# A change to a kernel

A Trainium2 kernel in raw Bass. Each change is traced through the code before it is run; then its result is given, and at the end why.

## The inputs

From the reference program:

~~~python
kernel_name = 'mk_xattn_seq_d4_seqx_r4_0947b1'
~~~

The reference program's inputs, by name, type and shape:

~~~text
x: float32 [4, 512, 256]
ctx_1024: float32 [4, 512, 256]
mask_BxSxS_ik0: int32 [4, 512, 512]
mask_BxSxS2_if1: int32 [4, 512, 512]
mask_BxSxS2_ik0: int32 [4, 512, 512]
L0_xattn_Wq1: float32 [16, 256, 16]
L0_xattn_Wk1: float32 [16, 256, 16]
L0_xattn_Wv1: float32 [16, 256, 16]
L0_xattn_Wq2: float32 [16, 256, 16]
L0_xattn_Wk2: float32 [16, 256, 16]
L0_xattn_Wv2: float32 [16, 256, 16]
L0_xattn_ln1_g: float32 [256]
L0_xattn_ln1_b: float32 [256]
L0_xattn_ln2_g: float32 [256]
L0_xattn_ln2_b: float32 [256]
L0_xattn_ln3_g: float32 [256]
L0_xattn_ln3_b: float32 [256]
L0_xattn_fc1_w: float32 [256, 256]
L0_xattn_fc1_b: float32 [256]
L0_xattn_fc2_w: float32 [256, 256]
L0_xattn_fc2_b: float32 [256]
L1_xattn_norm1_w: float32 [256]
L1_xattn_norm2_w: float32 [256]
L1_xattn_norm3_w: float32 [256]
L1_xattn_sa_wq: float32 [256, 256]
L1_xattn_sa_wk: float32 [256, 256]
L1_xattn_sa_wv: float32 [256, 256]
L1_xattn_sa_wo: float32 [256, 256]
L1_xattn_ca_wq: float32 [256, 256]
L1_xattn_ca_wk: float32 [256, 256]
L1_xattn_ca_wv: float32 [256, 256]
L1_xattn_ca_wo: float32 [256, 256]
L1_xattn_gate_w: float32 [8, 256]
L1_xattn_exp_w1: float32 [8, 1024, 256]
L1_xattn_exp_w2: float32 [8, 256, 1024]
L1_xattn_sh_w1: float32 [1024, 256]
L1_xattn_sh_w2: float32 [256, 1024]
L2_xattn_sa_wq: float32 [256, 256]
L2_xattn_sa_bq: float32 [256]
L2_xattn_sa_wk: float32 [256, 256]
L2_xattn_sa_bk: float32 [256]
L2_xattn_sa_wv: float32 [256, 256]
L2_xattn_sa_bv: float32 [256]
L2_xattn_sa_wo: float32 [256, 256]
L2_xattn_sa_bo: float32 [256]
L2_xattn_ca_wq: float32 [256, 256]
L2_xattn_ca_bq: float32 [256]
L2_xattn_ca_wk: float32 [256, 256]
L2_xattn_ca_bk: float32 [256]
L2_xattn_ca_wv: float32 [256, 256]
L2_xattn_ca_bv: float32 [256]
L2_xattn_ca_wo: float32 [256, 256]
L2_xattn_ca_bo: float32 [256]
L2_xattn_ff_w1: float32 [256, 1024]
L2_xattn_ff_b1: float32 [1024]
L2_xattn_ff_w2: float32 [1024, 256]
L2_xattn_ff_b2: float32 [256]
L2_xattn_ln1_g: float32 [256]
L2_xattn_ln1_b: float32 [256]
L2_xattn_ln2_g: float32 [256]
L2_xattn_ln2_b: float32 [256]
L2_xattn_ln3_g: float32 [256]
L2_xattn_ln3_b: float32 [256]
L3_xattn_Wq: float32 [256, 256]
L3_xattn_bq: float32 [256]
L3_xattn_Wk: float32 [256, 256]
L3_xattn_bk: float32 [256]
L3_xattn_Wv: float32 [256, 256]
L3_xattn_bv: float32 [256]
L3_xattn_gamma: float32 [256]
L3_xattn_beta: float32 [256]
~~~

## The kernel

This version passes the check below. Parts that the changes do not touch are left out, as marked.

~~~python
from contextlib import ExitStack
import concourse.bass as bass
from concourse import mybir
F32 = mybir.dt.float32
F32R = mybir.dt.float32r
BF16 = mybir.dt.bfloat16
I32 = mybir.dt.int32
U32 = mybir.dt.uint32
ALU = mybir.AluOpType
ACT = mybir.ActivationFunctionType
AX = mybir.AxisListType
B, S, D = 4, 512, 256
P = 128
KB = D // P
QT = S // P
NT = B * QT
E, HID = 8, 4 * D
HB = HID // P
SLOTS = 512
G = SLOTS // P
GS = 2 * G
# ... lines 22 to 25 left out
ROW_HIGH, ROW_PEN, ROW_LOW = 3, 7, 35
class Stage:
    def __init__(self, name, dk=16, causal=False, mask=None, length=False, kv="self", rms=False,
                 wo=False, bias=False, ln=True, eps=1e-5):
        self.name, self.dk, self.causal, self.mask, self.length = name, dk, causal, mask, length
        self.kv, self.rms, self.wo, self.bias, self.ln, self.eps = kv, rms, wo, bias, ln, eps
        self.heads = D // dk
        self.slot = 2 * dk
        self.per_group = P // self.slot
# ... lines 35 to 44 left out
ATT = [
    Stage("L0 self", causal=True, length=True),
    Stage("L0 cross", length=True, kv="mctx"),
# ... lines 48 to 51 left out
    Stage("L3", dk=32, causal=True, kv="ctx", bias=True, eps=1e-6),
]
SL = 2 * P
TILES = (2 * NT * P + E * (SL - 1)) // SL
HALVES = 2 * TILES
class Feed:
    def __init__(self, hb):
        self.hb = hb
        self.width = hb * P * 2 * KB
        self.chunks = self.width // S
        self.blocks = QT * hb
# ... lines 63 to 69 stand in the diff
        total = self.start = 1 if unit == 1 else 0
        for st in ORDER:
            self.base[st] = total
            total += (per.get(st, 0) * B + (after or {}).get(st, 0)) * unit
        self.total = total
    def at(self, st, b, k):
        b, off = b if isinstance(b, tuple) else (b, 0)
        per = self.per.get(st, 0) * self.unit
        return b * per + (self.base[st] + off * per + k * self.unit)
class Tally:
    def __init__(self, sem, unit=1):
        self.sem, self.unit, self.count, self.value = sem, unit, 0, {}
    def mark(self, *key):
        self.count += self.unit
        self.value[key] = self.count
    def at(self, *key):
        return self.sem, self.value.get(key, 0)
# ... lines 87 to 92 left out
    for qt in range(QT):
# ... lines 94 to 131 left out
        for st in stages:
# ... lines 133 to 159 left out
def build(nc, io, ctx):
    def sb(name, shape, dt):
        return ctx.enter_context(nc.sbuf_tensor(name, shape, dt))
    def sem(name):
        return ctx.enter_context(nc.semaphore(name))
    def signal(name, unit=1, after=None, **per):
# ... lines 166 to 170 left out
        return Signal(sem(name), out, unit, after)
    def tally(name, unit=1):
        return Tally(sem(name), unit)
    att = {f"a{n}": s for n, s in enumerate(ATT)}
    X = sb("X", [P, NT, D], F32)
# ... lines 176 to 178 left out
    raw = sb("raw", [P, 2 * KB * HID], F32)
    wcolf = sb("wcolf", [P, HB], F32)
    wrowf = sb("wrowf", [P, 3, D], F32)
    y = sb("y", [P, 2, D], F32)
    xh = sb("xh", [P, 2, D], F32)
    junk = sb("junk", [P, D], F32)
    identf = sb("identf", [P, P], F32)
# ... lines 186 to 202 left out
    SB = [ctx.enter_context(nc.psum_tensor(f"scores{n}", [P, 2, S], F32)) for n in range(2)]
    RB = [ctx.enter_context(nc.psum_tensor(f"ring{n}", [P, S], F32)) for n in range(3)]
    OB = ctx.enter_context(nc.psum_tensor("outputs", [P, S], F32))
    RING = [SB[n // 2][:, n % 2, :] for n in range(4)]
    OUTS = [RB[0], RB[1], OB, RB[2]]
# ... lines 208 to 213 left out
    c_blank = sem("c_blank")
    c_fixed = sem("c_fixed")
    c_static = sem("c_static")
# ... lines 217 to 233 left out
    c_kv = tally("c_kv", 16)
# ... lines 235 to 249 left out
    def counted(name, f):
        return Signal(sem(name), {}, 1, {st: f(FEED[st]) for st in FEED})
    token_blocks = {st: QT * KB for st in FEED}
    c_raw = sem("c_raw")
    c_rawb = sem("c_rawb")
    c_turned = Signal(sem("c_turned"), {}, 1, token_blocks)
    c_thigh = Signal(sem("c_thigh"), {}, 1, token_blocks)
    c_tlow = Signal(sem("c_tlow"), {}, 1, token_blocks)
    c_whigh = counted("c_whigh", lambda f: f.chunks)
    c_wlow = counted("c_wlow", lambda f: f.chunks)
# ... lines 260 to 262 left out
    c_h = counted("c_h", lambda f: NT)
    c_hD = counted("c_hD", lambda f: NT)
# ... lines 265 to 299 left out
    m_sum = [sem(f"m_sum{b}") for b in range(B)]
# ... lines 301 to 306 left out
    def wait_x(eng, st, b):
        before = ORDER[ORDER.index(st) - 1]
        if st == "a0":
            eng.wait_ge(*((c_x0, 16) if type(b) is int and b == 0 else (c_x, 16)))
        elif before == "moe":
            eng.wait_ge(m_x, b + 1)
        elif before in FEED:
            eng.wait_ge(c_xout.sem, c_xout.at(before, b, QT))
        else:
            eng.wait_ge(*x_done[before, b, QT - 1])
# ... lines 317 to 329 left out
    def moments(dve, st, b, qt):
        r = qt % 2
        dve.drain()
        dve.bn_stats(bn[:, r, :], y[:, r, :])
        dve.drain()
        dve.bn_aggr(mv[:, r, :], bn[:, r, :]).then_inc(c_var.sem, 1)
    def centre(dve, st, b, qt):
        r = qt % 2
        dve.wait_ge(c_rstd.sem, c_rstd.at(st, b, qt + 1))
# ... lines 339 to 344 stand in the diff
            return
        hb = D // P if st == "f0" else HB
# ... lines 347 to 377 stand in the diff
        if masked:
            ints = sb("ints", [P, QT, D], F32)
            maski = ints[:, :, :].rearrange("p q d -> p (q d)").bitcast(I32).rearrange("p (q n) -> p q n", q=2)
# ... lines 381 to 384 left out
        if length:
            cn = ints
            tables = swapped[0:8, :].rearrange("p (t k n) -> p t k n", t=2, k=KB)
            pen, energy = tables[:, 0, :, :].bitcast(F32R), tables[:, 1, :, :]
            amax = sb("amax", [P, 2, QT], F32)
# ... lines 390 to 398 stand in the diff
            if kind == "S":
                for e in range(2):
                    ring["S", j, n, e] = len(turns)
                    turns.append((c_rD, ("S", j, n, e)))
            elif kind in RINGED:
                ring[kind, j, n] = len(turns)
                by = "D" if kind == "V" and att[units[j][0]].bias else RINGED[kind][n]
# ... lines 406 to 411 left out
        def fresh(j):
            m = j // 4
            return length and not att[units[m][0]].length and att[units[m - 1][0]].length
        def stack_transfers(j):
            return 9 if att[units[j // 4][0]].length or fresh(j) else 7
# ... lines 417 to 484 left out
        def _(sp):
            def weights(n):
                k = n % 2
                sp.dma_start(wt[:, k, :, :], io[f"w{n}"]).then_inc(c_w[k], 16)
                sp.dma_start(wcol[:, k, :], io[f"col{n}"]).then_inc(c_w[k], 16)
                sp.dma_start(wrow[:, k, :, :], io[f"row{n}"]).then_inc(c_w[k], 16)
            def same(src, count):
                return src.unsqueeze(1).to_broadcast([src.shape[0], count, src.shape[1]])
            def stack(j):
# ... lines 494 to 505 left out
                sp.dma_start(stacks[ROW_HIGH:P:32, 2 * u:2 * u + 2, 0, :].bitcast(F32),
                             same(fixed[0:4, 0, :], 2)).then_inc(done, 16)
# ... lines 508 to 517 left out
            def minimum_rows(j):
# ... lines 519 to 521 left out
                for t in range(2):
                    sp.dma_start(stacks[ROW_HIGH:P:32, 2 * u + t, 0, :].bitcast(F32),
                                 mrow[4 * t:4 * t + 4, j % 2, :].bitcast(F32)).then_inc(done, 16)
            if first:
                tokens = io["x"].rearrange("b (q p) d -> p (b q) d", p=P)
                sp.dma_start(X[:, 0:QT, :], tokens[:, 0:QT, :]).then_inc(c_x0, 16)
                sp.dma_start(identf[:, :], io["identf"]).then_inc(c_first, 16)
                weights(0)
                for dst, name in ((identb, "identb"), (causal, "causal"), (iota, "iota"), (gw, "gw"),
                                  (iota8, "iota8"), (norm3, "norm3")):
                    sp.dma_start(dst[(slice(None),) * len(dst.shape)], io[name]).then_inc(c_const, 16)
                sp.dma_start(X[:, QT:NT, :], tokens[:, QT:NT, :]).then_inc(c_x, 16)
                weights(1)
# ... lines 535 to 548 stand in the diff
                if kind == "mrows":
# ... lines 550 to 555 stand in the diff
                if kind == "cnld":
                    _, b, _, _ = stage_of(j)
                    sp.wait_ge(*c_ring.at("c", j - 1, 1))
                    sp.dma_start(cn[:, :, :], io["ctx"][b:b + 1, :, :]
                                 .rearrange("o (q p) d -> p (o q) d", p=P)).then_inc(c_cn.sem, 16)
                if kind == "maskld":
                    _, b, a, _ = stage_of(j)
# ... lines 563 to 565 left out
                    sp.dma_start(maski[:, :, :], io[f"mask{a.mask}"][b:b + 1, n * 2 * P:(n + 1) * 2 * P, :]
# ... lines 567 to 574 left out
                if kind == "wload":
                    st, b, _, _ = stage_of(j)
                    before = ORDER[ORDER.index(st) - 1]
                    sp.wait_ge(*x_done[f"a{int(st[1:]) - 1}", B - 1, QT - 1])
                    weights(int(st[1:]) + 1)
                if kind == "rawload":
                    st, _, _, _ = stage_of(j)
                    if st == "a0":
                        sp.wait_ge(m_cleared, 32)
                    if st == "a2":
                        sp.wait_ge(*c_rD.at("fy", base + 7, QT - 1))
                    load_feed(sp, RAW[st])
                if kind == "ln" and last and n == QT - 1:
                    _, b, _, _ = stage_of(j)
                    for t in range(QT):
                        sp.wait_ge(*c_done.at(j, t))
                    sp.dma_start(io["out"][b:b + 1, :, :].rearrange("o (q p) d -> p (o q) d", p=P),
                                 X[:, b * QT:(b + 1) * QT, :]).then_inc(c_out.sem, 16)
            if last:
                sp.wait_ge(c_out.sem, c_out.count)
        @block.gpsimd
        def _(pool):
            def scale(n):
                a, k = ATT[n], n % 2
                wait_weights(pool, n)
                wq = wt[:, k, :, WQ:WK]
                pool.tensor_scalar(wq, wq, -a.dk ** -0.5, None, ALU.mult)
                pool.tensor_scalar(wcol[:, k, 0:KB], wcol[:, k, 0:KB], -a.dk ** -0.5, None, ALU.mult)
                pool.drain()
                pool.sem_inc(c_ready, 1)
            if first:
                for s in (c_rstd, c_xout):
                    pool.sem_inc(s.sem, s.start)
                pool.memset(raw[:, :], 0.0).then_inc(m_zero, 1)
                for eps, column in eps_of.items():
# ... lines 610 to 624 stand in the diff
                pool.wait_ge(*c_hi.at("q", j, blk))
                pool.wait_ge(*c_rD.at("q", j, blk))
                pool.wait_ge(*c_ring.at("len", j - 1, blk))
                pool.tensor_tensor(qz[:, blk, :, :], parts[:, blk, 1::-1, 0:1].bitcast(F32).to_broadcast([P, 2, 32]),
# ... lines 629 to 653 left out
            for kind, j, n in work:
# ... lines 655 to 658 left out
                if kind == "wscale":
                    st, _, _, _ = stage_of(j)
                    scale(int(st[1:]) + 1)
                if kind == "tokens":
                    st, b, a, _ = stage_of(j)
                    tiles = X[:, b * QT:(b + 1) * QT, :]
                    if a.rms:
# ... lines 666 to 668 left out
                        pool.tensor_tensor(xs[:, :, :], tiles, tiles, ALU.mult).then_inc(c_squares.sem, 1)
# ... lines 670 to 674 left out
                if kind == "norms":
                    st, b, a, _ = stage_of(j)
# ... lines 677 to 687 left out
                if kind in ("ln", "fl"):
# ... lines 689 to 691 left out
                    gamma, beta = (wrow[:, k, 2, :], wrow[:, k, 3, :]) if kind == "ln" else (wrowf[:, 1, :], wrowf[:, 2, :])
                    if kind == "fl" and j == base + 4 and n == 0:
# ... lines 694 to 700 left out
                    pool.tensor_tensor(xh[:, r, :], xh[:, r, :], gamma, ALU.mult)
                    pool.drain()
                    pool.tensor_tensor(tile(b, n), xh[:, r, :], beta, ALU.add).then_inc(c_done.sem, 1)
        @block.tensor
# ... lines 705 to 710 stand in the diff
            def key_scores(j, h):
                m, u = divmod(j, 4)
                _, _, a, _ = stage_of(m)
                kb, p = divmod(h, couples)
# ... lines 715 to 718 left out
                for e in range(2):
                    rows, g = a.place(u, 2 * p + e)
                    last = pe.matmul(scores_bank(j, h)[:, e, q0:S], K[rows, g, kb * P:(kb + 1) * P],
                                     Q[rows, g, q0:S], start=True, stop=not (a.causal or a.mask is not None))
                if not (a.causal or a.mask is not None):
                    last.then_inc(c_st.sem, 1)
            def key_penalties(j, h):
                m, u = divmod(j, 4)
                _, _, a, _ = stage_of(m)
                kb, _ = divmod(h, couples)
# ... lines 729 to 743 left out
            def query_scores(j, n):
                m, u = divmod(j, 4)
                _, _, a, _ = stage_of(m)
# ... lines 747 to 763 left out
            def outputs(j, kb):
                m, u = divmod(j, 4)
                _, _, a, _ = stage_of(m)
                q0 = a.since(kb)
                pe.wait_ge(*c_exp.at(j, (kb + 1) * couples - 1))
                if kb == 0:
                    pe.wait_ge(*c_oT.at(j - 1))
                    if u == 0:
                        given = c_rD if a.bias else c_rA
                        pe.wait_ge(*given.at("V", m, 1))
# ... lines 774 to 782 left out
            for kind, j, n in work:
# ... lines 784 to 817 left out
                if kind in ("q", "k"):
# ... lines 819 to 822 left out
                    if n == 0 and kind == "k" and a.kv == "ctx":
                        pe.wait_ge(*c_kv.at(j))
# ... lines 825 to 858 left out
                if kind == "fh":
                    if n == 0:
                        pe.wait_ge(c_raw, 16)
# ... lines 862 to 888 left out
        def _(act):
# ... lines 890 to 892 left out
            for kind, j, n in work:
                if kind == "exp":
                    m, u = divmod(j, 4)
                    _, _, a, _ = stage_of(m)
# ... lines 897 to 899 left out
                    if p == 0:
                        act.wait_ge(*c_pv.at(*divmod(4 * j + kb - 2, 4)))
                    act.activation(probT[:, kb % 2, 2 * p:2 * p + 2, q0:S], scores_bank(j, n)[:, :, q0:S], ACT.Exp,
                                   bias=0.0, scale=-1.0).then_inc(c_exp.sem, 1)
# ... lines 904 to 909 left out
                if kind == "m":
                    act.wait_ge(*c_ring.at("m", j, 0))
                    act.wait_ge(*c_mrows[j % 2].at(j - 2))
                    act.activation(mrow[:, j % 2, :], bank("m", j, 0)[0:8, :], ACT.Copy).then_inc(c_rA.sem, 1)
                if kind == "len":
                    act.wait_ge(*c_ring.at("len", j, n))
                    act.wait_ge(*c_pen.at(j - 1, n))
                    act.activation(energy[:, n, :], bank("len", j, n)[0:8, :], ACT.Copy).then_inc(c_rA.sem, 1)
                if kind == "fx" and n == 0:
                    act.wait_ge(*c_ring.at("fx", j, 0))
                    act.activation(x2T[:, 0, :], bank("fx", j, 0)[:, :], ACT.Copy).then_inc(c_rA.sem, 1)
# ... lines 921 to 929 left out
                if kind == "x" and n == 0:
                    act.wait_ge(*c_ring.at("x", j, 0))
                    if a.rms:
                        act.wait_ge(c_ready, int(st[1:]) + 1)
                        act.activation(xT[:, 0, :], bank("x", j, 0)[:, :], ACT.Identity, bias=0.0,
                                       scale=wcol[:, k, 4:5]).then_inc(c_rA.sem, 1)
                    else:
                        act.activation(xT[:, 0, :], bank("x", j, 0)[:, :], ACT.Copy).then_inc(c_rA.sem, 1)
                if kind == "c" and n == 0:
                    act.wait_ge(*c_ring.at("c", j, 0))
                    act.activation(kvT[:, 0, :], bank("c", j, 0)[:, :], ACT.Copy).then_inc(c_rA.sem, 1)
                if kind in ("q", "k"):
# ... lines 942 to 948 left out
                    act.activation(parts[:, n, high[kind], :], bank(kind, j, n)[:, :], ACT.Identity,
                                   bias=wcol[:, k, col:col + 1], scale=1.0).then_inc(c_hi.sem, 1)
                if kind == "V" and not a.bias:
                    if j == base and n == 0:
                        act.wait_ge(c_blank, number + 1)
                    act.wait_ge(*c_ring.at("V", j, n))
# ... lines 955 to 958 left out
                if kind == "mT":
                    act.wait_ge(*c_ring.at("mT", j, n))
                    act.activation(maskT[:, j % 2, n, :], bank("mT", j, n)[:, :], ACT.Copy).then_inc(c_rA.sem, 1)
                if kind == "ot":
                    act.wait_ge(*c_ring.at("ot", j, n))
                    act.wait_ge(*c_ring.at("y", j, n - 2))
                    act.activation(oTn[:, n % 2, :, :].rearrange("p k n -> p (k n)"), bank("ot", j, n)[:, 0:D],
                                   ACT.Copy).then_inc(c_rA.sem, 1)
        @block.vector
        def _(dve):
# ... lines 969 to 983 left out
            for kind, j, n in work:
                if kind == "S":
                    m, u = divmod(j, 4)
                    _, _, a, _ = stage_of(m)
# ... lines 988 to 1001 left out
                if kind == "split":
# ... lines 1003 to 1007 left out
                    dve.scalar_tensor_tensor(out=mx[:, j % 2, :, 1:8:apart], in0=negm[:, j % 3, :, :], scalar=-1.0,
                                             in1=mx[:, j % 2, :, 0:8:apart].bitcast(F32), op0=ALU.mult,
                                             op1=ALU.subtract).then_inc(c_split.sem, 1)
# ... lines 1011 to 1034 left out
                if kind == "c" and n == 1:
                    dve.wait_ge(*c_ring.at("c", j, 1))
                    dve.tensor_copy(kvT[:, 1, :], bank("c", j, 1)[:, :]).then_inc(c_rD.sem, 1)
                if kind in ("q", "k"):
# ... lines 1039 to 1042 left out
                    dve.scalar_tensor_tensor(
                        out=parts[:, n, low[kind], :], in0=bank(kind, j, n)[:, :],
                        scalar=wcol[:, k, col:col + 1], in1=parts[:, n, high[kind], :].bitcast(F32),
                        op0=ALU.add, op1=ALU.subtract).then_inc(c_rD.sem, 1)
                if kind == "V" and a.bias:
                    if j == base and n == 0:
                        dve.wait_ge(c_blank, number + 1)
                    dve.wait_ge(*c_ring.at("V", j, n))
                    dve.tensor_tensor(V[:, j % 2, 2 * n:2 * n + 2, :].rearrange("p t (h s) -> p t h s", s=slot)
# ... lines 1052 to 1054 left out
                                      .to_broadcast([P, 2, heads, a.dk]), ALU.add).then_inc(c_rD.sem, 1)
                if kind == "on":
# ... lines 1057 to 1068 left out
                    else:
                        dve.tensor_tensor(given, view[:, :, 0:a.dk], share, ALU.mult).then_inc(c_rD.sem, 1)
# ... lines 1071 to 1074 left out
                if kind == "y":
# ... lines 1076 to 1079 left out
                    else:
                        dve.tensor_tensor(junk[:, :], out, wrow[:, k, 1, :], ALU.add).then_inc(c_rD.sem, 1)
# ... lines 1082 to 1084 left out
                if kind == "fx" and n == 1:
                    dve.wait_ge(*c_ring.at("fx", j, 1))
                    dve.tensor_copy(x2T[:, 1, :], bank("fx", j, 1)[:, :]).then_inc(c_rD.sem, 1)
                if kind == "fy":
# ... lines 1089 to 1091 left out
                    dve.tensor_tensor(junk[:, :], bank("fy", j, n)[:, 0:D], wrowf[:, 0, :], ALU.add)\
                        .then_inc(c_rD.sem, 1)
                    dve.drain()
                    dve.scalar_tensor_tensor(out=y[:, n % 2, :], in0=junk[:, :],
# ... lines 1096 to 1098 left out
                if kind in ("ln", "fl"):
                    r = n % 2
                    key = (j,) if kind == "ln" else ("f0", j)
                    dve.wait_ge(*c_root.at(*key, n))
# ... lines 1103 to 1109 stand in the diff
            return mem.enter_context(nc.sbuf_tensor(f"{name}_{st}", shape, dt))
        tokens = sb("tokens", [P, 2, KB, B * S], F32R)
# ... lines 1112 to 1118 stand in the diff
        def w2(part, n):
            c = KB * f.hb * P + n * D
# ... lines 1121 to 1129 stand in the diff
                    deviation(pool, st, n // QT, n % QT, 1e-5)
                if n >= 1:
# ... lines 1132 to 1155 stand in the diff
                            last = pe.matmul(bank, w1(a, kb, n), tokens[:, c, kb, unit * S:(unit + 1) * S],
                                             start=(kb == 0 and (a, c) == PARTS[0]),
                                             stop=(kb == KB - 1 and (a, c) == PARTS[-1]))
                    last.then_inc(c_hid.sem, 1)
# ... lines 1160 to 1169 stand in the diff
                                             stop=(n == f.hb - 1 and (a, c) == PARTS[-1]))
                        if n == f.hb - 1:
                            last.then_inc(c_h.sem, 1)
# ... lines 1173 to 1187 stand in the diff
                act.wait_ge(c_low.sem, c_low.at(st, 0, max(m - 1, 0)))
                for dst in (hidden[:, m % 4, 0, :], whole[:, m % 2, :]):
                    last = act.activation(dst, RING[m % 4], ACT.Relu, bias=wcolf[:, n:n + 1], scale=1.0)
# ... lines 1191 to 1230 stand in the diff
        UNITS = QT * HB
        SHARED = UNITS
        STEPS = SHARED + 4 * TILES
        def sb(name, shape, dt):
            return mem.enter_context(nc.sbuf_tensor(f"{name}_moe", shape, dt))
        tokens = sb("tokens", [P, 2, KB, B * S], F32R)
        weights = sb("weights", [P, 2, 2, W], F32R)
        whole = sb("whole", [P, 2, S], F32)
        hidden = sb("hidden", [P, 4, 2, S], F32R)
        area = sb("area", [P, NT * D], F32)
        rowsT = sb("rowsT", [P, 2, 2, KB, SL], F32R)
        gwp = sb("gwp", [P, KB, 2, E], F32R)
        topi = sb("topi", [P, NT, E], U32)
        gap = sb("gap", [P, 2, NT], F32)
        gate = sb("gate", [P, 2, NT], F32)
        token_no = sb("token_no", [P, NT], F32)
# ... lines 1247 to 1268 left out
        block = mem.enter_context(nc.Block())
        OHW = 2 * HALVES + P
        GATHERED, SCALED = 2 * QT * D, 3 * QT * D
        def xs(b):
# ... lines 1273 to 1303 left out
        def _(sp):
            for b in range(B):
                sp.wait_ge(m_xs, b + 1)
                sp.dma_start(spread_rows[b * QT * P:(b + 1) * QT * P, :].rearrange("(q p) d -> p q d", p=P), xs(b))\
                    .then_inc(m_store, 16)
            sp.wait_ge(m_tiles, 1)
            for i in range(TILES):
                e = sp.value_load(expert_i[0:1, i:i + 1], min_val=0, max_val=E)
                for c in range(4):
                    sp.wait_ge(m_wlow, 4 * i + c + 1)
                    sp.dma_start(raw[:, quarter(c)], io["moew"][bass.ds(e, 1), :, quarter(c)]
                                 .rearrange("o p n -> (o p) n")).then_inc(m_raw[c], 16)
            sp.wait_ge(m_scatter, 32 * TILES)
            for b in range(B):
                sp.dma_start(xs(b), total[b * QT * P:(b + 1) * QT * P, :].rearrange("(q p) d -> p q d", p=P))\
                    .then_inc(m_sum[b], 16)
        @block.gpsimd
        def _(pool):
# ... lines 1322 to 1368 left out
        def _(pe):
# ... lines 1370 to 1381 left out
            def first_layer(s):
# ... lines 1383 to 1392 left out
                if i < 0:
                    unit, n = divmod(q, HB)
# ... lines 1395 to 1408 left out
            def second_layer(s):
                i, q = step(s)
                pe.wait_ge(m_low, s + 1)
                if i < 0:
                    unit, n = divmod(q, HB)
                    for t in range(QT):
                        if n == 0 and unit:
                            pe.wait_ge(m_added, (unit - 1) * QT + t + 1)
# ... lines 1417 to 1454 left out
            def inverses(k):
                pe.wait_ge(m_onehot, k + 1)
                _, _, lane, pair = onehot(k)
# ... lines 1458 to 1489 left out
        def _(act):
# ... lines 1491 to 1497 left out
            def scale_out(i):
# ... lines 1499 to 1501 left out
                for j in range(2):
                    last = act.activation(scaled(i, j), tile_out(i, j), ACT.Identity, bias=0.0,
                                          scale=slot_gate[:, 2 * i + j:2 * i + j + 1])
# ... lines 1505 to 1508 left out
            for j in range(QT * KB):
# ... lines 1510 to 1516 left out
                act.activation(tokens[:, 0, kb, b * S:(b + 1) * S], RING[j % 4], ACT.Identity, bias=0.0,
                               scale=norm3[:, kb:kb + 1]).then_inc(m_thigh, 1)
            act.wait_ge(m_gap, 1)
            act.activation(gap[:, 1, :], gap[:, 0, :], ACT.Exp).then_inc(m_gate, 1)
            for s in range(STEPS):
# ... lines 1522 to 1528 left out
                if 0 <= nxt < TILES:
                    whigh(nxt, at)
                    if at == ROWS_AT:
                        act.wait_ge(m_rows, nxt + 1)
                        for kb in range(KB):
                            act.activation(rowsT[:, nxt % 2, 0, kb, :], TURN[:, kb * SL:(kb + 1) * SL], ACT.Identity,
                                           bias=0.0, scale=norm3[:, kb:kb + 1]).then_inc(m_rowhigh, 1)
# ... lines 1536 to 1539 left out
        def _(dve):
# ... lines 1541 to 1553 left out
            def add(unit):
                for t in range(QT):
                    n = unit * QT + t
                    dve.wait_ge(m_unit, n + 1)
                    dve.tensor_tensor(X[:, n, :], unit_out(t), X[:, n, :], ALU.add).then_inc(m_added, 1)
            def best():
# ... lines 1560 to 1568 left out
                dve.tensor_tensor(gap[:, 0, :], top[:, :, 1], top[:, :, 0], ALU.subtract).then_inc(m_gap, 1)
# ... lines 1570 to 1629 left out
            def onehots(k):
                c, n = divmod(k * QT, NT)
                number, weight, lane, _ = onehot(k)
# ... lines 1633 to 1685 left out
            wait_x(dve, "moe", B - 1)
# ... lines 1687 to 1700 left out
            for s in range(STEPS):
                dve.wait_ge(m_high, s + 1)
                dve.tensor_tensor(hidden[:, s % 4, 1, :], whole[:, s % 2, :],
                                  hidden[:, s % 4, 0, :].bitcast(F32), ALU.subtract).then_inc(m_low, 1)
                nxt, at = divmod(s - SHARED + 4, 4)
                if 0 <= nxt < TILES:
                    wlow(nxt, at)
                    if at == ROWS_AT:
                        dve.wait_ge(m_rowhigh, (nxt + 1) * KB)
                        for kb in range(KB):
                            dve.scalar_tensor_tensor(
                                out=rowsT[:, nxt % 2, 1, kb, :], in0=TURN[:, kb * SL:(kb + 1) * SL],
                                scalar=norm3[:, kb:kb + 1], in1=rowsT[:, nxt % 2, 0, kb, :].bitcast(F32),
                                op0=ALU.mult, op1=ALU.subtract).then_inc(m_rowlow, 1)
# ... lines 1715 to 1717 left out
                if u >= 0 and u % HB == 0 and u // HB < QT:
                    add(u // HB)
            for b in range(B):
# ... lines 1721 to 1734 stand in the diff
    import concourse.bacc as bacc
    from concourse.bass_utils import run_bass_kernel_spmd
    v = {name: np.asarray(a) for name, a in inputs.items()}
    def rows(w):
        return w.reshape(-1, P, w.shape[-1]).transpose(1, 0, 2)
# ... lines 1740 to 1766 left out
    for st, w1, b1, w2, b2, g, be in (
            ("f0", v[L0 + "fc1_w"].T, v[L0 + "fc1_b"], v[L0 + "fc2_w"].T, v[L0 + "fc2_b"],
             v[L0 + "ln3_g"], v[L0 + "ln3_b"]),
            ("f2", v[L2 + "ff_w1"], v[L2 + "ff_b1"], v[L2 + "ff_w2"], v[L2 + "ff_b2"],
             v[L2 + "ln3_g"], v[L2 + "ln3_b"])):
# ... lines 1772 to 1787 left out
    for dk in (16, 32):
# ... lines 1789 to 1793 left out
    io = {name: nc.dram_tensor(f"in_{name}", a.shape, mybir.dt.from_np(a.dtype), kind="ExternalInput").ap()
          for name, a in arrays.items()}
    io["out"] = nc.dram_tensor("out", (B, S, D), F32, kind="ExternalOutput").ap()
# ... lines 1797 to 1800 left out
~~~

## The check

Each version is built for the chip and then run in the instruction-level simulator with its race detector on. The run must end, and the outputs must be finite and agree with the reference within bounds. A version can fail by a data race, a semaphore race, a deadlock, NaN or inf, wrong values, a read of memory that it has not written, or a refusal by the build. The simulator fills memory that was never written with NaN and refuses most reads of bytes that still belong to an earlier tile. The race detector takes semaphore waits and drains, with what follows from them, as order. Queue order serves between TensorE's matmuls and transposes, except in the row-tile case below; on another engine it does not order a compute instruction's write after an earlier compute instruction's read, whatever the distance. It also counts as data races, when nothing orders them, two engines on one PSUM bank and 32-partition quadrant, reads included; two matmuls from different row tiles of one tiling mode into one bank and quadrant; and two Pool instructions in which different Q7 cores both read or both write the same 16 partitions, the cores being counted from each operand's start partition. A wait on an engine's compute instruction covers its earlier compute instructions. Most reads of SBUF or PSUM bytes last written under another tensor's name are refused, padding included.

## Change 1, to the kernel above

~~~diff
--- before.py
+++ after.py
@@ -63,7 +63,7 @@
         self.ahead = 2
 FEED = {"f2": Feed(HB)}
 ORDER = ["a0", "a1", "f0", "a2", "a3", "moe", "a4", "a5", "f2", "a6"]
-BLOCKS = [["a0", "a1", "a2", "a3"], ["moe"], ["a4", "a5"], ["f2"], ["a6"]]
+BLOCKS = [["a0", "a1", "a2", "a3"], ["moe"], ["a4", "a5"], ["f2", "a6"]]
 class Signal:
     def __init__(self, sem, per, unit=1, after=None):
         self.sem, self.per, self.unit, self.base = sem, per, unit, {}
@@ -339,6 +339,11 @@
         dve.wait_ge(c_xout.sem, c_xout.at(st, b, max(qt - 1, 0)))
         dve.tensor_scalar(xh[:, r, :], y[:, r, :], mv[:, r, 0:1], rstd[:, r, :], ALU.subtract,
                           ALU.mult).then_inc(c_xh.sem, 1)
+    def blank_values(pool, V, a):
+        pool.memset(V[:, :, :, :], 0.0)
+        pool.drain()
+        pool.memset(V[:, :, :, :].rearrange("p n t (h s) -> p (n t h) s", s=a.slot)[:, :, a.dk:a.dk + 1], 1.0)\
+            .then_inc(c_blank, 1)
     def load_feed(sp, st):
         if st == "moe":
             sp.dma_start(raw[:, :], io["moew"][E:E + 1, :, :].rearrange("o p n -> (o p) n")).then_inc(c_raw, 16)
@@ -347,31 +352,38 @@
         sp.dma_start(wcolf[:, 0:hb], io[f"{st}col"]).then_inc(c_rawb, 16)
         sp.dma_start(wrowf[:, :, :], io[f"{st}row"]).then_inc(c_rawb, 16)
         sp.dma_start(raw[:, 0:hb * P * 2 * KB], io[f"{st}w"]).then_inc(c_raw, 16)
-    def attention_block(mem, stages):
+    held = {}
+    def attention_block(mem, stages, block=None, kept=None):
         def sb(name, shape, dt):
             return mem.enter_context(nc.sbuf_tensor(f"{name}_{stages[0]}", shape, dt))
-        base = sum(B * len(s) for s in BLOCKS[:BLOCKS.index(stages)] if s[0][0] == "a")
+        def hold(name, shape, dt):
+            if name not in held:
+                held[name] = (kept or mem).enter_context(nc.sbuf_tensor(f"{name}_{stages[0]}", shape, dt))
+            return held[name]
+        follows = block is not None
+        base = B * int(stages[0][1:])
         units = {base + n: unit for n, unit in enumerate((st, b) for st in stages for b in range(B))}
         a0 = att[stages[0]]
         heads, slot, group, couples, halves = a0.heads, a0.slot, a0.per_group, a0.couples, a0.halves
         first, last = stages[0] == ORDER[0], stages[-1] == ORDER[-1]
         length = any(att[st].length for st in stages)
         masked = any(att[st].mask is not None for st in stages)
-        number = sum(s[0][0] == "a" for s in BLOCKS[:BLOCKS.index(stages)])
-        xs = sb("xs", [P, QT, D], F32)
+        number = {"a0": 0, "a4": 1, "a6": 2}[stages[0]]
+        kvT = hold("kvT", [P, KB, S], F32)
+        stacks = hold("stacks", [P, GS, 2, S], F32R)
+        narrow = hold("narrow", [64, 2, S], F32R)
+        V = hold("V", [P, 2, QT, SLOTS], F32)
+        if not follows:
+            xs = sb("xs", [P, QT, D], F32)
         xT = sb("xT", [P, KB, S], F32)
-        kvT = sb("kvT", [P, KB, S], F32)
         parts = sb("parts", [P, KB, 4, S], F32R)
+        probT = sb("probT", [P, 2, a0.per_group, S], F32)
+        oT = sb("oT", [P, G, S], F32)
         high, low = {"q": 1, "k": 2}, {"q": 0, "k": 3}
-        stacks = sb("stacks", [P, GS, 2, S], F32R)
         Q, K = stacks[:, :, 0, :], stacks[:, :, 1, :]
-        narrow = sb("narrow", [64, 2, S], F32R)
         mrow, fixed = narrow[0:8, :, :], narrow[32:64, :, :].bitcast(F32)
         negm = sb("negm", [P, 3, QT, group], F32)
         mx = sb("mx", [P, 2, QT, 32], F32R)
-        V = sb("V", [P, 2, QT, SLOTS], F32)
-        probT = sb("probT", [P, 2, group, S], F32)
-        oT = sb("oT", [P, G, S], F32)
         o = sb("o", [P, 2, D], F32)
         oTn = sb("oTn", [P, 2, KB, P], F32)
         rinv = sb("rinv", [P, heads, 1], F32)
@@ -390,9 +402,11 @@
             qz = sb("qz", [P, KB, 2, 32], F32R)
             iota = sb("iota", [16, S], F32)
             lens = sb("lens", [8, KB, 4], F32)
-        x2T = xs[:, :, :].rearrange("p q d -> p (q d)").rearrange("p (k n) -> p k n", k=KB)
-        hT = [o[:, :, :].rearrange("p r d -> p (r d)"), oTn[:, :, :, :].rearrange("p r k n -> p (r k n)")]
-        block = mem.enter_context(nc.Block())
+        if masked:
+            x2T = xs[:, :, :].rearrange("p q d -> p (q d)").rearrange("p (k n) -> p k n", k=KB)
+            hT = [o[:, :, :].rearrange("p r d -> p (r d)"), oTn[:, :, :, :].rearrange("p r k n -> p (r k n)")]
+        if not follows:
+            block = mem.enter_context(nc.Block())
         work = list(schedule(stages, base))
         ring, turns = {}, []
         for kind, j, n in work:
@@ -535,14 +549,16 @@
                 sp.wait_ge(m_zero, 1)
                 sp.dma_start(total[0:NT * P, :].rearrange("(p n) d -> p (n d)", p=P), raw[:, :]).then_inc(m_cleared, 16)
                 sp.dma_start(total[NT * P:(NT + 2) * P, :].rearrange("(p n) d -> p (n d)", p=P), raw[:, 0:2 * D])                    .then_inc(m_cleared, 16)
-            sp.wait_ge(c_fixed, number + 1)
-            sp.dma_start(stacks[ROW_HIGH:P:4, :, :, :].rearrange("p g a n -> p (g a) n").bitcast(F32),
-                         same(fixed[0:32, 0, :], 2 * GS)).then_inc(c_static, 16)
-            sp.wait_ge(c_static, 48 * number + 16)
-            sp.dma_start(stacks[ROW_HIGH:P:32, :, 1, :].bitcast(F32), same(fixed[0:4, 1, :], GS)).then_inc(c_static, 16)
-            sp.dma_start(stacks[ROW_PEN:P:64, :, 0, :].bitcast(F32),
-                         same(fixed[0:2, 1 if length else 0, :], GS)).then_inc(c_static, 16)
-            sp.wait_ge(c_static, 48 * (number + 1))
+            if not follows:
+                sp.wait_ge(c_fixed, number + 1)
+                sp.dma_start(stacks[ROW_HIGH:P:4, :, :, :].rearrange("p g a n -> p (g a) n").bitcast(F32),
+                             same(fixed[0:32, 0, :], 2 * GS)).then_inc(c_static, 16)
+                sp.wait_ge(c_static, 48 * number + 16)
+                sp.dma_start(stacks[ROW_HIGH:P:32, :, 1, :].bitcast(F32), same(fixed[0:4, 1, :], GS))\
+                    .then_inc(c_static, 16)
+                sp.dma_start(stacks[ROW_PEN:P:64, :, 0, :].bitcast(F32),
+                             same(fixed[0:2, 1 if length else 0, :], GS)).then_inc(c_static, 16)
+                sp.wait_ge(c_static, 48 * (number + 1))
             for kind, j, n in work:
                 if kind == "stack":
                     stack(j)
@@ -550,6 +566,8 @@
                     minimum_rows(j)
                 if kind == "kvld":
                     _, b, _, _ = stage_of(j)
+                    if follows and j == base:
+                        continue
                     sp.wait_ge(*c_ring.at("V", j - 1, 1))
                     sp.dma_start(kvT[:, :, :], io["ctxT"][b:b + 1, :, :, :]
                                  .rearrange("o p k n -> (o p) k n")).then_inc(c_kv.sem, 16)
@@ -610,15 +628,13 @@
                     pool.memset(column, eps)
                 pool.memset(minus_half[:, :], -0.5)
                 pool.drain()
-            pool.memset(fixed[:, 0, :], 0.0)
-            pool.memset(fixed[:, 1, :], 1.0).then_inc(c_fixed, 1)
-            pool.drain()
-            if first:
-                scale(0)
-            pool.memset(V[:, :, :, :], 0.0)
-            pool.drain()
-            pool.memset(V[:, :, :, :].rearrange("p n t (h s) -> p (n t h) s", s=slot)[:, :, a0.dk:a0.dk + 1], 1.0)\
-                .then_inc(c_blank, 1)
+            if not follows:
+                pool.memset(fixed[:, 0, :], 0.0)
+                pool.memset(fixed[:, 1, :], 1.0).then_inc(c_fixed, 1)
+                pool.drain()
+                if first:
+                    scale(0)
+                blank_values(pool, V, a0)
             def first_query(j, blk):
                 if j == 0 and blk == 0:
                     pool.wait_ge(c_selz, 1)
@@ -705,6 +721,8 @@
         def _(pe):
             def bank_free(*key):
                 n = ring[key]
+                if n < 3 and follows:
+                    pe.wait_ge(c_hD.sem, c_hD.at("f2", 0, NT - QT + (1, 2, 4)[n]))
                 if n >= 3:
                     given, before = turns[n - 3]
                     pe.wait_ge(*given.at(*before))
@@ -1103,7 +1121,7 @@
                     dve.wait_ge(*c_done.at(*key, n - 2))
                     dve.tensor_scalar(xh[:, r, :], y[:, r, :], mv[:, r, 0:1], rstd[:, r, :], ALU.subtract,
                                       ALU.mult).then_inc(c_centred.sem, 1)
-    def feed_block(mem, stages):
+    def feed_block(mem, stages, block):
         st = stages[0]
         f = FEED[st]
         def sb(name, shape, dt):
@@ -1112,7 +1130,10 @@
         weights = sb("weights", [P, 2, 2 * KB * HID], F32R)
         whole = sb("whole", [P, 2, S], F32)
         hidden = sb("hidden", [P, 4, 2, S], F32R)
-        block = mem.enter_context(nc.Block())
+        evicted = raw[:, 0:QT * D].rearrange("p (t d) -> p t d", d=D)
+        def turned(j):
+            return RING[j % 4] if j < 2 or j >= 6 else OUTS[j - 2][:, :]
+        order = [0, 1, 6, 7, 2, 3, 4, 5]
         def w1(part, kb, n):
             c = kb * f.hb * P + n * P
             return weights[:, part, c:c + P]
@@ -1121,9 +1142,16 @@
             return weights[:, part, c:c + D]
         def chunk(q):
             return slice(q * S, (q + 1) * S)
+        def split_at(n):
+            return range(0, f.chunks // 2) if n == 1 else range(f.chunks // 2 + n - 4, f.chunks // 2 + n - 3) if n >= 4 else ()
         landed = 48
+        @block.sync
+        def _(sp):
+            sp.dma_start(held["kvT"][:, :, :], io["ctxT"][0:1, :, :, :].rearrange("o p k n -> (o p) k n"))\
+                .then_inc(c_kv.sem, 16)
         @block.gpsimd
         def _(pool):
+            blank_values(pool, held["V"], att["a6"])
             pool.wait_ge(c_rawb, 64)
             for n in range(NT + 1):
                 if n < NT:
@@ -1132,24 +1160,22 @@
                     gain(pool, st, (n - 1) // QT, (n - 1) % QT, wrowf[:, 1, :], wrowf[:, 2, :])
         @block.tensor
         def _(pe):
-            for b in range(B):
-                for kb in range(KB):
-                    j = b * KB + kb
-                    if j == 0:
-                        wait_x(pe, st, B - 1)
-                    if j >= 4:
-                        pe.wait_ge(c_tlow.sem, c_tlow.at(st, 0, j - 3))
-                    for qt in range(QT):
-                        last = pe.transpose(RING[j % 4][:, qt * P:(qt + 1) * P],
-                                            X[:, b * QT + qt, kb * P:(kb + 1) * P], identf[:, :])
-                    last.then_inc(c_turned.sem, 1)
-            pe.wait_ge(c_tlow.sem, c_tlow.at(st, 0, QT * KB))
+            for j in order:
+                b, kb = divmod(j, KB)
+                wait_x(pe, st, b)
+                for qt in range(QT):
+                    last = pe.transpose(turned(j)[:, qt * P:(qt + 1) * P], X[:, b * QT + qt, kb * P:(kb + 1) * P],
+                                        identf[:, :])
+                last.then_inc(c_turned.sem, 1)
             for m in range(f.blocks + f.ahead):
                 if m < f.blocks:
                     unit, n = m // f.hb, m % f.hb
                     bank = RING[m % 4]
                     if m == 0:
-                        pe.wait_ge(c_wlow.sem, c_wlow.at(st, 0, f.chunks))
+                        pe.wait_ge(c_tlow.sem, c_tlow.at(st, 0, 2))
+                        pe.wait_ge(c_wlow.sem, c_wlow.at(st, 0, f.chunks // 2))
+                    if m == 2:
+                        pe.wait_ge(c_tlow.sem, c_tlow.at(st, 0, 4))
                     pe.wait_ge(c_high.sem, c_high.at(st, 0, max(m - 3, 0)))
                     for kb in range(KB):
                         for a, c in PARTS:
@@ -1160,10 +1186,13 @@
                 i = m - f.ahead
                 if i >= 0:
                     unit, n = i // f.hb, i % f.hb
+                    if i == 0:
+                        pe.wait_ge(c_tlow.sem, c_tlow.at(st, 0, QT * KB))
+                        pe.wait_ge(c_wlow.sem, c_wlow.at(st, 0, f.chunks))
                     pe.wait_ge(c_low.sem, c_low.at(st, 0, i + 1))
                     for t in range(QT):
-                        if n == 0:
-                            pe.wait_ge(c_hD.sem, c_hD.at(st, 0, max(unit - 1, 0) * QT + (t + 1 if unit else 0)))
+                        if n == 0 and unit >= 1:
+                            pe.wait_ge(c_hD.sem, c_hD.at(st, 0, (unit - 1) * QT + t + 1))
                         for a, c in PARTS:
                             last = pe.matmul(OUTS[t][:, 0:D], hidden[:, i % 4, a, t * P:(t + 1) * P],
                                              w2(c, n), start=(n == 0 and (a, c) == PARTS[0]),
@@ -1173,15 +1202,13 @@
         @block.scalar
         def _(act):
             act.wait_ge(c_rawb, 64)
-            wait_x(act, st, B - 1)
-            for j in range(QT * KB):
+            act.wait_ge(c_raw, landed)
+            for n, j in enumerate(order):
                 b, kb = j // KB, j % KB
-                if j == 0:
-                    act.wait_ge(c_raw, landed)
-                if j < f.chunks:
-                    act.activation(weights[:, 0, chunk(j)], raw[:, chunk(j)], ACT.Copy).then_inc(c_whigh.sem, 1)
-                act.wait_ge(c_turned.sem, c_turned.at(st, 0, j + 1))
-                act.activation(tokens[:, 0, kb, b * S:(b + 1) * S], RING[j % 4], ACT.Copy).then_inc(c_thigh.sem, 1)
+                act.wait_ge(c_turned.sem, c_turned.at(st, 0, n + 1))
+                act.activation(tokens[:, 0, kb, b * S:(b + 1) * S], turned(j), ACT.Copy).then_inc(c_thigh.sem, 1)
+                for q in split_at(n):
+                    act.activation(weights[:, 0, chunk(q)], raw[:, chunk(q)], ACT.Copy).then_inc(c_whigh.sem, 1)
             for m in range(f.blocks):
                 n = m % f.hb
                 act.wait_ge(c_hid.sem, c_hid.at(st, 0, m + 1))
@@ -1191,40 +1218,43 @@
                 last.then_inc(c_high.sem, 1)
         @block.vector
         def _(dve):
-            def add(unit):
+            def evict(unit):
                 for t in range(QT):
-                    n = unit * QT + t
                     dve.wait_ge(c_h.sem, c_h.at(st, 0, unit * QT + t + 1))
-                    dve.tensor_tensor(junk[:, :], OUTS[t][:, 0:D], wrowf[:, 0, :], ALU.add).then_inc(c_hD.sem, 1)
-                    dve.drain()
-                    dve.tensor_tensor(y[:, t % 2, :], junk[:, :], X[:, n, :], ALU.add)
-                    moments(dve, st, unit, t)
-                    if n >= 1:
-                        centre(dve, st, (n - 1) // QT, (n - 1) % QT)
-                if unit == QT - 1:
-                    centre(dve, st, unit, QT - 1)
+                    dve.tensor_tensor(evicted[:, t, :], OUTS[t][:, 0:D], wrowf[:, 0, :], ALU.add).then_inc(c_hD.sem, 1)
+            def add(unit, t):
+                n = unit * QT + t
+                dve.drain()
+                dve.tensor_tensor(y[:, t % 2, :], evicted[:, t, :], X[:, n, :], ALU.add)
+                moments(dve, st, unit, t)
+                if n >= 1:
+                    centre(dve, st, (n - 1) // QT, (n - 1) % QT)
             dve.wait_ge(c_rawb, 64)
-            wait_x(dve, st, B - 1)
-            for j in range(QT * KB):
+            for n, j in enumerate(order):
                 b, kb = j // KB, j % KB
-                dve.wait_ge(c_thigh.sem, c_thigh.at(st, 0, j + 1))
+                dve.wait_ge(c_thigh.sem, c_thigh.at(st, 0, n + 1))
                 dve.scalar_tensor_tensor(
-                    out=tokens[:, 1, kb, b * S:(b + 1) * S], in0=RING[j % 4],
+                    out=tokens[:, 1, kb, b * S:(b + 1) * S], in0=turned(j),
                     scalar=1.0, in1=tokens[:, 0, kb, b * S:(b + 1) * S].bitcast(F32),
                     op0=ALU.mult, op1=ALU.subtract).then_inc(c_tlow.sem, 1)
-                if j < f.chunks:
-                    dve.wait_ge(c_whigh.sem, c_whigh.at(st, 0, j + 1))
-                    dve.tensor_tensor(weights[:, 1, chunk(j)], raw[:, chunk(j)],
-                                      weights[:, 0, chunk(j)].bitcast(F32), ALU.subtract)\
+                for q in split_at(n):
+                    dve.wait_ge(c_whigh.sem, c_whigh.at(st, 0, q + 1))
+                    dve.tensor_tensor(weights[:, 1, chunk(q)], raw[:, chunk(q)],
+                                      weights[:, 0, chunk(q)].bitcast(F32), ALU.subtract)\
                         .then_inc(c_wlow.sem, 1)
             for m in range(f.blocks):
                 dve.wait_ge(c_high.sem, c_high.at(st, 0, m + 1))
                 dve.tensor_tensor(hidden[:, m % 4, 1, :], whole[:, m % 2, :],
                                   hidden[:, m % 4, 0, :].bitcast(F32), ALU.subtract).then_inc(c_low.sem, 1)
-                i = m - f.ahead + 1
-                if i >= f.hb and i % f.hb == 0:
-                    add(i // f.hb - 1)
-            add(QT - 1)
+                unit, t = divmod(m - f.ahead + 1, f.hb)
+                if unit >= 1 and t == 0:
+                    evict(unit - 1)
+                if unit >= 1 and 1 <= t <= QT:
+                    add(unit - 1, t - 1)
+            evict(QT - 1)
+            for t in range(QT):
+                add(QT - 1, t)
+            centre(dve, st, QT - 1, QT - 1)
     def routed_block(mem):
         W = 2 * KB * HID
         QW = W // 4
@@ -1721,14 +1751,19 @@
                 dve.wait_ge(m_sum[b], 16)
                 dve.tensor_tensor(X[:, b * QT:(b + 1) * QT, :], X[:, b * QT:(b + 1) * QT, :], xs(b), ALU.add)\
                     .then_inc(m_x, 1)
-    for stages in BLOCKS:
+    with ExitStack() as mem:
+        attention_block(mem, BLOCKS[0])
+    held.clear()
+    with ExitStack() as mem:
+        routed_block(mem)
+    with ExitStack() as kept:
         with ExitStack() as mem:
-            if stages[0] in FEED:
-                feed_block(mem, stages)
-            elif stages[0] == "moe":
-                routed_block(mem)
-            else:
-                attention_block(mem, stages)
+            attention_block(mem, BLOCKS[2], kept=kept)
+        block = kept.enter_context(nc.Block())
+        with ExitStack() as mem:
+            feed_block(mem, BLOCKS[3][0:1], block)
+        with ExitStack() as mem:
+            attention_block(mem, BLOCKS[3][1:], block)
 def kernel(**inputs):
     import ml_dtypes
     import numpy as np
~~~

### Trace

1. Hunks, in order.
- `BLOCKS`: f2 and a6 form one entry.
- `blank_values`: the two `V` memsets and the `c_blank` increment become a helper.
- `attention_block` head: `hold` keeps `kvT`, `stacks`, `narrow`, `V` across scopes; `follows`, `base`, `number` are redefined; `xs` exists only if not `follows`; `probT`, `oT` move up.
- `x2T`, `hT` only if `masked`; no new Block when `follows`.
- SP: static `stacks` rows (`c_fixed`, `c_static`) skipped when `follows`.
- `kvld`: skipped for `j == base` when `follows`.
- Pool: `fixed` memsets, drain, V blanking skipped when `follows`.
- `bank_free`: `c_hD` wait for ring turns 0 to 2.
- `feed_block`: shared `block`, `evicted` in `raw`, `turned`, `order`, `split_at`, `kvT` DMA on `c_kv`, V blanking.
- Feed PE, ACT, DVE: transposes into eight banks, moved `c_tlow`, `c_wlow`, `c_hD` waits, `evict` split from `add`.
- Driver: `kept` scope; feed and a6 share one Block, each with its own `mem`.

2. Constants. KB=2, QT=4, NT=16, HB=8; `f.width`=4096, `f.chunks`=8, `f.blocks`=32. Old `base` for a4: 4·4=16, for a6: 16+8=24; new 4·4=16 and 4·6=24. `number` was 0, 1, 2 and stays so. `c_blank` reaches 3 through the feed's `blank_values`, which meets a6's `wait_ge(c_blank, number + 1)`.

3. Feed transposes. `order` gives j=0,1 → RING[0], RING[1]; j=6,7 → RING[2], RING[3]; j=2..5 → OUTS[0..3]. These are eight distinct banks, so the removed `c_tlow` wait at `j - 3` has nothing left to guard. ACT reads position n after `c_turned` n+1, DVE after `c_thigh` n+1, so the two never share a bank at once.

4. Does layer 1 overwrite a bank still being read? m=0 waits `c_tlow` 2: positions 0 and 1, which are RING[0], RING[1] and all tokens of unit 0. m=2 waits `c_tlow` 4, which frees RING[2], RING[3]. i=0 comes in the trip m=2 and waits `c_tlow` 8 before writing OUTS; unit 1 tokens are first read at m=8, after it. Closed.

5. Weight chunks. `split_at(1)` is 0..3; `split_at(4..7)` gives 4, 5, 6, 7. Increments come in q order, total 8. `w1` ends at column 1·1024+7·128+128=2048, which is chunks 0..3, so `c_wlow` 4 suffices; `w2` starts at 2048 and waits for 8. On DVE, `c_tlow` 2 precedes the four chunk splits, and ACT's chunks wait only for `c_rawb`, `c_raw` and `c_turned`. No cycle.

6. `evict` and `add` timing. `divmod(m - 1, 8)`: m=9 → evict(0), m=10..13 → add(0, 0..3); m=17 → evict(1); m=25 → evict(2), adds to m=29; m=31 gives (3, 6), nothing. evict(0) needs `c_h` 1..4, from i=7 at PE trip m=9, which needs `c_low` 8, given at DVE m=7. PE i=8 (trip 10) waits `c_hD` 1..4 from evict(0). No deadlock arises here.

7. `evicted` is `raw[:, 0:1024]`, chunks 0 and 1, fp32 SBUF under the name `raw`. ACT's reads precede `c_whigh`, which DVE waited on. DVE's own reads precede `c_wlow`, which PE waits on before the matmuls behind `c_h`. The read in `add` follows `dve.drain()`, and the drains in `moments` order the next `evict` after it. Ordered throughout.

8. a6 PSUM ring. The waits are `c_hD` 12+1=13, 12+2=14, 12+4=16. evict(3) t=0 reads RB[0] (13), t=1 RB[1] (14), t=2 OB (15), t=3 RB[2] (16). If turn n uses RB[n], each wait matches, and 16 also covers OB. `bank` is left out. SB is last read by ACT before `c_high`, which DVE's `c_low` and then `c_hD` follow.

9. Held tensors. The `kvT` DMA and `blank_values` open the new Block, after a5's Block closed. `c_kv` gets one increment for the skipped `kvld`, so `c_kv.at(24)` is met provided the marks in the left-out lines are unchanged. `qz`-style tensors do not apply, since a6 has `length=False`.

10. Static rows of `stacks`: a6 has dk=32, slot 64, and now inherits rows written in the a4 block. The skipped DMAs zeroed partitions 3, 7, 11, … 127 in both halves, then set ones on K rows 3, 35, 67, 99 and zeros on Q rows 7, 71. These do not depend on dk. Whether a4/a5 `stack` transfers leave those rows fit for a6 depends on lines 48 to 51, 494 to 505 and 508 to 517, which are left out; open, and it would show as wrong values. `fresh(j)` needs `length`, so `stack_transfers` stays 7.

11. SBUF reuse without a Block boundary. `kept` holds kvT 4096 + stacks 32768 + narrow 4096 + V 16384 B. Does `hold` allocate legally? In the a4 call the four `hold` lines run before any `sb`, so the order is last-in first-out. The feed's `mem` then takes tokens 32768, weights 32768, whole 4096, hidden 16384 B, and closes. a6's `mem` takes xT 4096, parts 16384, probT 2·2·512·4=8192, oT 8192, total 36864, then negm, mx, o, oTn, rinv. With allocation in order, these land on `tokens` and the first KiB of `weights`, short of `whole` and `hidden`.

12. Who orders a6's writes after the feed's reads of those bytes? `tokens` and `weights` are last read by PE: layer 1 at m=31, layer 2 at i=31. ACT writes `xT[:, 0, :]` after `c_ring.at("x", j, 0)`, a PE increment behind every feed matmul; a wait on an engine's compute instruction covers its earlier compute instructions. DVE writes come after evict(3), which waits `c_h` 16. `parts` and `probT` on ACT both follow PE waits. Each is written under its new name before it is read, as the printed copy lines show; the writers of `oT`, `negm`, `mx` are partly left out.

13. Space. The feed now needs 86016+57344=143360 B beside X 16384 and raw 16384; the globals of lines 176 to 178 and 186 to 202 are left out, so no total can be formed. A refusal stays possible, since the feed grows by 56 KiB.

14. `xs` in a6. The printed use sits under `if a.rms`; a6 has rms false. `x2T`, `hT` serve f0 kinds; `masked` must hold for block a0..a3, and the masks stand in left-out lines. In the a6 call `xs` is unbound, and any unprinted use would fail the build.

15. a6's DVE writes to `y`, `xh` follow the feed on the same queue. Its first "on" step for b=0 comes after many PE waits that follow `wait_x` on `c_xout`. The last feed `gain` on Pool reads `xh`; a6's "ln" waits `c_done.at(j, n - 2)`, which is 0 for n=0 and 1. Ordering then rests on `c_root`: Pool issues a6's root work after its feed `gain`, and the wait on `c_root` covers earlier Pool compute instructions if a Pool compute instruction increments it, which is left out.

16. Weighing. No printed line yields a certain fault. Possible ones, by order of meeting: a space refusal (13), a seam race on `xh` or reused SBUF (12, 15), stale static rows (10). The riskiest new access is ACT's write of `xT` over `tokens`, closed by `act.wait_ge(*c_ring.at("x", j, 0))`. A pass is the likeliest single outcome.

Verdict before the run: it passes the check (chance of passing: 57 in 100).

### Result

The version passed the check. It also gave the right result on a Trainium2 chip.

## Why change 1 passed

A near version failed with a data race:

~~~text
PsumBankConflict: PSUM bank conflict (core 0): DVE READ(ring0) and the earlier PE WRITE(ring0) both use PSUM bank 4, partitions 0-31, and nothing orders them: the earlier instruction is PE instruction #12402 and engine DVE is only synchronized with PE instructions through #12384.
Prior Instruction I-31558 :  PE Matmult out=[dt.float32@ring0_set+256:[[512, 128], [1, 256]]] in=[dt.float32r@weights_f2_set+6144:[[8192, 128], [1, 256]], dt.float32r@hidden_f2_set:[[4096, 128], [1, 128]]] start_tensor_calc=False stop_tensor_calc=False tile_size=(128, 128) tile_position=(0, 0) 
[cut]
~~~

From that version to this one:

~~~diff
--- before.py
+++ after.py
@@ -1131,6 +1131,5 @@
         whole = sb("whole", [P, 2, S], F32)
         hidden = sb("hidden", [P, 4, 2, S], F32R)
-        def out(unit, t):
-            return OUTS[t][:, unit % 2 * D:unit % 2 * D + D]
+        evicted = raw[:, 0:QT * D].rearrange("p (t d) -> p t d", d=D)
         def turned(j):
             return RING[j % 4] if j < 2 or j >= 6 else OUTS[j - 2][:, :]
@@ -1193,8 +1192,8 @@
                     pe.wait_ge(c_low.sem, c_low.at(st, 0, i + 1))
                     for t in range(QT):
-                        if n == 0 and unit >= 2:
-                            pe.wait_ge(c_hD.sem, c_hD.at(st, 0, (unit - 2) * QT + t + 1))
+                        if n == 0 and unit >= 1:
+                            pe.wait_ge(c_hD.sem, c_hD.at(st, 0, (unit - 1) * QT + t + 1))
                         for a, c in PARTS:
-                            last = pe.matmul(out(unit, t), hidden[:, i % 4, a, t * P:(t + 1) * P],
+                            last = pe.matmul(OUTS[t][:, 0:D], hidden[:, i % 4, a, t * P:(t + 1) * P],
                                              w2(c, n), start=(n == 0 and (a, c) == PARTS[0]),
                                              stop=(n == f.hb - 1 and (a, c) == PARTS[-1]))
@@ -1220,10 +1219,12 @@
         @block.vector
         def _(dve):
+            def evict(unit):
+                for t in range(QT):
+                    dve.wait_ge(c_h.sem, c_h.at(st, 0, unit * QT + t + 1))
+                    dve.tensor_tensor(evicted[:, t, :], OUTS[t][:, 0:D], wrowf[:, 0, :], ALU.add).then_inc(c_hD.sem, 1)
             def add(unit, t):
                 n = unit * QT + t
-                dve.wait_ge(c_h.sem, c_h.at(st, 0, n + 1))
-                dve.tensor_tensor(junk[:, :], out(unit, t), wrowf[:, 0, :], ALU.add).then_inc(c_hD.sem, 1)
-                dve.drain()
-                dve.tensor_tensor(y[:, t % 2, :], junk[:, :], X[:, n, :], ALU.add)
+                dve.drain()
+                dve.tensor_tensor(y[:, t % 2, :], evicted[:, t, :], X[:, n, :], ALU.add)
                 moments(dve, st, unit, t)
                 if n >= 1:
@@ -1247,6 +1248,9 @@
                                   hidden[:, m % 4, 0, :].bitcast(F32), ALU.subtract).then_inc(c_low.sem, 1)
                 unit, t = divmod(m - f.ahead + 1, f.hb)
-                if unit >= 1 and t < QT:
-                    add(unit - 1, t)
+                if unit >= 1 and t == 0:
+                    evict(unit - 1)
+                if unit >= 1 and 1 <= t <= QT:
+                    add(unit - 1, t - 1)
+            evict(QT - 1)
             for t in range(QT):
                 add(QT - 1, t)
~~~

The exposed place is the hand-over of the four `OUTS` banks between PE and DVE in `feed_block`. DVE's `evict` reads `OUTS[t][:, 0:D]` after `c_h` reaches `unit * QT + t + 1`. PE opens the next unit only behind `pe.wait_ge(c_hD.sem, c_hD.at(st, 0, (unit - 1) * QT + t + 1))`. Each bank thus has one engine at a time. The kernel before the change had the same wait on the previous unit.

The near version alternated halves of one bank with `out(unit, t)` and waited only on `unit - 2`. Unit 1 had no `c_hD` wait and could write columns 256 to 511 while DVE read columns 0 to 255. The message fits: `ring0_set+256` is the odd half of `OUTS[0]`, and `weights_f2_set+6144` is 4096 + 2048, part 1 of `w2` at n=0. The DVE read is not named; it is likely the `junk` add on `out(0, 0)`.

The rule is from the Trainium skill, "PSUM — Partial Sum Buffer": two engines in one bank and quadrant collide even at different addresses. The message agrees. The near version on a chip: not run.

The copies into `evicted` free the four banks one after another, before that unit's `add` work, so the slower `add` work reads only SBUF.

The trace in hindsight. Steps 6 and 8 carry the result: they list the `c_h` and `c_hD` waits with correct counts. Step 6 tested them for deadlock alone, not as the bank guard, and step 16 named `xT` as the riskiest access instead.

Step 11 is false in "the first KiB of `weights`": the listed tensors total 42112 B, which is 9344 B past `tokens`, given its assumed allocation order.

Steps 8, 9, 10, 12, 13, 14 and 15 rested partly on left-out lines. The pass settles space, `xs`, the `c_kv` count and the seam races for the checked run; the right values settle the static rows for these inputs.

To carry over. When a change moves or delays the evacuation of PSUM outputs, check for each bank that PE's first write of a unit waits on the read of the last unit that used that bank. Two column halves of one bank are not a double buffer.
